# A change to a kernel

A Trainium2 kernel in raw Bass. Each change is traced through the code before it is run; then its result is given, and at the end why.

## The kernel

This version passes the check below. Parts that the changes do not touch are left out, as marked.

~~~python
from contextlib import ExitStack
import concourse.bass as bass
import numpy as np
from concourse import mybir
P = 128
F32 = mybir.dt.float32
BF16 = mybir.dt.bfloat16
FP16 = mybir.dt.float16
I32 = mybir.dt.int32
U32 = mybir.dt.uint32
ALU = mybir.AluOpType
ACT = mybir.ActivationFunctionType
AX_X = mybir.AxisListType.X
DM = 512
DC = DM // P
HEADS = 16
KV = 4
G = HEADS // KV
DH = 128
HALF = DH // 2
SEQ = 512
NT = SEQ // P
SUB = 32
NSUB = P // SUB
EPS = 1e-5
GATE_NORM = 16.0
ROPE_THETA = 10000.0
HUGE = 3.0e38
NEG = -1.0e30
THREE = ((0, 0), (0, 1), (1, 0))
X_SCALE = 2.0 ** 10
W_SCALE = 2.0 ** 10
O_SCALE = 2.0 ** 8
def attention_phase(nc, x, w_q, w_k, w_v, w_o, consts, x2, acc, rows):
    B = x.shape[0]
    QK = (G + 1) * DH
    with ExitStack() as ctx:
        def sb(name, shape, dt=F32):
            return ctx.enter_context(nc.sbuf_tensor(name, shape, dt))
        def sem(name):
            return ctx.enter_context(nc.semaphore(name))
# ... lines 42 to 87 left out
        qkv_ps = ctx.enter_context(nc.psum_tensor("qkv_ps", [P, 2 * 512], F32))
        tr_ps = [ctx.enter_context(nc.psum_tensor(f"tr_ps{n}", [P, 512], F32)) for n in range(2)]
        score_ps = [ctx.enter_context(nc.psum_tensor(f"score_ps{n}", [P, 512], F32)) for n in range(2)]
        out_ps = ctx.enter_context(nc.psum_tensor("out_ps", [P, 512], F32))
        prob_ps = [out_ps, ctx.enter_context(nc.psum_tensor("prob_ps", [P, 512], F32))]
        loaded = sem("constants_loaded")
# ... lines 94 to 100 left out
        table_cleared = sem("table_cleared")
# ... lines 102 to 152 left out
        PROJECTION = (0, 1, 3, 2)
        ALL_LOADS = 16 * 5
# ... lines 155 to 158 left out
        STAGES = len(stage)
# ... lines 160 to 181 left out
        def _(sp):
            sp.dma_start(x_in[:], x[0].rearrange("(i p) d -> p i d", p=P)).then_inc(x_loaded, 16)
            sp.dma_start(rope[:], consts["rope"].rearrange("(i p) a d -> p i a d", p=P)).then_inc(loaded, 16)
            for to, name in ((ident, "ident"), (upto, "upto"), (beyond, "beyond"), (keep, "keep")):
                sp.dma_start(to[:], consts[name]).then_inc(loaded, 16)
            for n in range(DC):
                sp.dma_start(stage[n], w_q[n * P:(n + 1) * P, :]).then_inc(stage_loaded[n], 16)
            for n, w in ((DC, w_k), (DC + 1, w_v)):
                sp.dma_start(stage[n].rearrange("p (c n) -> p c n", c=DC), w.rearrange("(c p) n -> p c n", p=P)).then_inc(stage_loaded[n], 16)
            for n in range(DC):
                sp.wait_ge(w_low, min(n + 2, DC + 1))
                sp.dma_start(wo_stage[n].rearrange("p (h n) -> p h n", h=G),
                             w_o[n * G * DH:(n + 1) * G * DH, :].rearrange("(h p) n -> p h n", p=P)).then_inc(stage_loaded[n + 1], 16)
            sp.wait_ge(w_low, STAGES + DC)
            sp.dma_start(x_acc[:], x[0].rearrange("(i p) d -> p i d", p=P)).then_inc(acc_loaded, 16)
            T, cap = B * SEQ, capacity(B * SEQ)
            sp.dma_start(rows.rearrange("(e c) n -> e c n", c=cap),
                         consts["empty"].unsqueeze(0).to_broadcast([E_, cap, ROW])).then_inc(table_cleared, 16)
            sp.dma_start(acc[T:T + cap, :], consts["empty"][:, 0:DM]).then_inc(table_cleared, 16)
            def next_in(b):
                sp.wait_ge(xn_turned, NT * b)
                sp.dma_start(x_in[:], x[b].rearrange("(i p) d -> p i d", p=P)).then_inc(x_loaded, 16)
            def store(b):
                for n in range(2):
                    sp.wait_ge(x2_added[n], KV * (NT // 2) * (b + 1))
                sp.dma_start(x2[b].rearrange("(i p) d -> p i d", p=P), x_acc[:]).then_inc(x2_stored, 16)
            def next_acc(b):
                sp.wait_ge(x2_stored, 16 * b)
                sp.dma_start(x_acc[:], x[b].rearrange("(i p) d -> p i d", p=P)).then_inc(acc_loaded, 16)
            if B > 1:
                next_in(1)
            if B > 2:
                with sp.Fori(0, B - 2) as b:
                    next_in(b + 2)
                    store(b)
                    next_acc(b + 1)
            if B > 1:
                store(B - 2)
                next_acc(B - 1)
            store(B - 1)
            sp.wait_ge(x2_stored, 16 * B)
            sp.wait_ge(table_cleared, 32)
        @block.gpsimd
        def _(pool):
            pool.wait_ge(loaded, ALL_LOADS)
            def rope_sines(a, i):
                pool.wait_ge(qk_ready, a + 1)
# ... lines 229 to 823 left out
E_ = 32
GROUPS = 8
TOP_GROUPS = 3
K = 4
FF = 256
FC = FF // P
SH = 512
SC = SH // P
ROUTE_SCALE = 2.5
FAR = 1.0e6
PICKED = -1.0e30
H_SCALE = 2.0 ** 6
def capacity(tokens):
    return -(-5 * tokens // (4 * E_))
def slot_tiles(cap):
    n = -(-cap // P)
    assert cap % n == 0
    return n, cap // n
AT_TOKEN = DM
AT_WEIGHTS = DM + 1
AT_SLOTS = AT_WEIGHTS + K
ROW = DM + 16
SETS = 5
class Held:
    def __init__(self, nc, ctx, cap):
        n_ct, ct = slot_tiles(cap)
        def sb(name, shape, dt=F32):
            return ctx.enter_context(nc.sbuf_tensor("held_" + name, shape, dt))
        self.room = sb("expert_w", [P, SETS, 3, DC * FF])
        self.ident = sb("ident", [P, P])
        self.own = sb("own", [ct, n_ct, E_])
        self.up_loaded = [ctx.enter_context(nc.semaphore(f"expert_up_loaded{n}")) for n in range(SETS)]
        self.down_loaded = [ctx.enter_context(nc.semaphore(f"expert_down_loaded{n}")) for n in range(SETS)]
    def gate(self, n):
        return self.room[:, n, 0, :].rearrange("p (c i) -> p c i", c=DC)
    def up(self, n):
        return self.room[:, n, 1, :].rearrange("p (c i) -> p c i", c=DC)
    def down(self, n):
        return self.room[:, n, 2, :].rearrange("p (c d) -> p c d", c=FC)
    def tail_room(self, n):
        flat = self.room[:, SETS - 2:SETS, :, :].rearrange("p n m w -> p (n m w)")
        return flat[:, n * 4 * DM:(n + 1) * 4 * DM].rearrange("p (r d) -> p r d", d=DM)
def load_expert(eng, held, w_gate, w_up, w_down, e):
    n = e % SETS
    eng.dma_start(held.gate(n), w_gate[e].rearrange("(c p) i -> p c i", p=P)).then_inc(held.up_loaded[n], 16)
    eng.dma_start(held.up(n), w_up[e].rearrange("(c p) i -> p c i", p=P)).then_inc(held.up_loaded[n], 16)
    eng.dma_start(held.down(n), w_down[e].rearrange("(c p) d -> p c d", p=P)).then_inc(held.down_loaded[n], 16)
def routing_phase(nc, x2, router_w, e_bias, shared_gate, shared_up, shared_down, consts, acc_dram, rows_dram, held,
                  w_gate, w_up, w_down):
    B = x2.shape[0]
    T = B * SEQ
    cap = capacity(T)
    GE = E_ // GROUPS
    RING = 3
    PICK_STEPS = 19
    PLACE_STEPS = 9
    with ExitStack() as ctx:
        def sb(name, shape, dt=F32):
            return ctx.enter_context(nc.sbuf_tensor("r_" + name, shape, dt))
        def sem(name):
            return ctx.enter_context(nc.semaphore("r_" + name))
        ident = held.ident
        before = sb("before", [P, P])
        before_b = sb("before_b", [P, P], BF16)
        ones_b = sb("ones_b", [P, P], BF16)
# ... lines 889 to 891 left out
        first = sb("first", [P, E_])
        which = sb("which", [P, E_])
        lower = sb("lower", [P, GROUPS, GROUPS])
        token = sb("token", [P, T // P])
        raw = [held.tail_room(n) for n in range(3)]
        turned_w = [[sb(f"w_t{n}_{part}", [P, 4, DM], FP16) for part in ("high", "low")] for n in range(3)]
        sg, su, sd = turned_w
        xr = [sb(f"xr{n}", [P, NT, DM]) for n in range(RING)]
# ... lines 900 to 926 left out
        picked = sb("picked", [P, NT, E_])
# ... lines 928 to 931 left out
        over = sb("over", [P, NT, E_])
        slot = sb("slot", [P, NT, E_])
# ... lines 934 to 937 left out
        tr_ps = [ctx.enter_context(nc.psum_tensor(f"r_tr_ps{n}", [P, 512], F32)) for n in range(2)]
        gate_ps = [ctx.enter_context(nc.psum_tensor(f"r_gate_ps{n}", [P, 512], F32)) for n in range(2)]
        up_ps = [ctx.enter_context(nc.psum_tensor(f"r_up_ps{n}", [P, 512], F32)) for n in range(2)]
        down_ps = gate_ps
        lg_ps = ctx.enter_context(nc.psum_tensor("r_lg_ps", [P, NT, E_], F32))
        pos_ps = ctx.enter_context(nc.psum_tensor("r_pos_ps", [P, NT, E_], F32))
        loaded = sem("loaded")
        cast = sem("cast")
        rw_turned = sem("rw_turned")
# ... lines 947 to 950 left out
        w_ready = sem("w_ready")
# ... lines 952 to 960 left out
        base_stored = sem("base_stored")
# ... lines 962 to 973 left out
        places_done = sem("places_done")
        place_step = sem("place_step")
        slots_step = sem("slots_step")
        slots_ready = sem("slots_ready")
        rest_cleared = sem("rest_cleared")
        token_copied = sem("token_copied")
        scattered = sem("scattered")
        ALL_LOADS = 16 * 9
        ONE_SCATTER = 16 * NT * K
        block = ctx.enter_context(nc.Block())
        @block.sync
        def _(sp):
            def load_x(b):
                sp.dma_start(xr[b % RING][:], x2[b].rearrange("(i p) d -> p i d", p=P)).then_inc(x_loaded[b % RING], 16)
            load_x(0)
            for to, name in ((ident, "ident"), (before, "before")):
                sp.dma_start(to[:], consts[name]).then_inc(loaded, 16)
            for to, w in zip(raw, (shared_gate, shared_up, shared_down)):
                sp.dma_start(to, w.rearrange("(r p) n -> p r n", p=P)).then_inc(shared_loaded, 16)
            sp.dma_start(rw[:], router_w).then_inc(loaded, 16)
            sp.dma_start(bias[:], e_bias.partition_broadcast(P)).then_inc(loaded, 16)
            sp.dma_start(first[:], consts["first"].partition_broadcast(P)).then_inc(loaded, 16)
            sp.dma_start(which[:], consts["which"].partition_broadcast(P)).then_inc(loaded, 16)
            sp.dma_start(lower[:], consts["lower"].partition_broadcast(P)).then_inc(loaded, 16)
            sp.dma_start(token[:], consts["token"]).then_inc(loaded, 16)
            sp.dma_start(held.own[:], consts["own"]).then_inc(loaded, 16)
            for b in range(1, min(RING, B)):
                load_x(b)
            for b in range(B):
                if b == max(B - 3, 0):
                    sp.wait_ge(w_ready, 12)
                    for e in range(SETS):
                        load_expert(sp, held, w_gate, w_up, w_down, e)
                sp.wait_ge(summed, NT * (b + 1))
                sp.dma_start(acc_dram[b * SEQ:(b + 1) * SEQ, :].rearrange("(i p) d -> p i d", p=P), xr[b % RING][:]).then_inc(base_stored, 16)
                if b + RING < B:
                    sp.wait_ge(base_stored, 16 * (b + 1))
                    load_x(b + RING)
            sp.wait_ge(base_stored, 16 * B)
        @block.gpsimd
        def _(pool):
            pool.wait_ge(loaded, ALL_LOADS)
            def y_low(b):
                for i in range(NT):
                    t = slice(i * P, (i + 1) * P)
                    if b >= 2:
                        pool.wait_ge(up_done, SC * (b - 1))
                    pool.wait_ge(y_high_ready, NT * b + i + 1)
                    nc.gpsimd.tensor_tensor(y_part[b % 2][1][:, :, t], y_t[:, :, t], y_part[b % 2][0][:, :, t],
                                            ALU.subtract).then_inc(y_low_ready, 1)
            def h_low(b, f):
                if b:
                    pool.wait_ge(down_done, NT * b)
                pool.wait_ge(h_high_ready, SC * b + f + 1)
                nc.gpsimd.tensor_tensor(h_part[1][:, f, :], h[:, f, :], h_part[0][:, f, :], ALU.subtract).then_inc(h_low_ready, 1)
            def copy_tokens(b):
                if b >= RING:
                    pool.wait_ge(scattered, ONE_SCATTER * (b - RING + 1))
                nc.gpsimd.tensor_copy(yn[b % RING][:, :, AT_TOKEN:AT_TOKEN + 1],
                                      token[:, b * NT:(b + 1) * NT].unsqueeze(2)).then_inc(token_copied, 1)
            def scatter(b, some):
                pool.wait_ge(rest_cleared, RING)
                pool.wait_ge(token_copied, b + 1)
                pool.wait_ge(yn_ready, NT * (b + 1))
                pool.wait_ge(slots_ready, b + 1)
                for n in some:
                    i, k = n // K, n % K
                    pool.indirect_dma_start(rows_dram, bass.IndirectOffsetOnAxis(ap=sk_i[:, i, k:k + 1], axis=0),
                                            yn[b % RING][:, i, :], None, bounds_check=E_ * cap - 1,
                                            oob_is_err=False).then_inc(scattered, 16)
            for n in range(RING):
                nc.gpsimd.memset(yn[n][:, :, AT_SLOTS + K:ROW], 0.0).then_inc(rest_cleared, 1)
            y_low(0)
            for b in range(B):
                if b < B - 1:
                    y_low(b + 1)
                copy_tokens(b)
                h_low(b, 0)
                scatter(b, range(0, 3))
                h_low(b, 1)
                scatter(b, range(3, 9))
                h_low(b, 2)
                scatter(b, range(9, 10))
                h_low(b, 3)
                scatter(b, range(10, NT * K))
            pool.wait_ge(scattered, ONE_SCATTER * B)
# ... lines 1060 to 1143 left out
        def _(pe):
# ... lines 1145 to 1176 left out
            def places(b):
                pe.wait_ge(picks_ready, b + 1)
                if b:
                    pe.wait_ge(place_step, PLACE_STEPS * b)
                for i in range(NT):
                    nc.tensor.matmul(pos_ps[:, i, :], before_b[:], picked_b[:, i, :], start=True, stop=False)
                    for other in range(i):
                        nc.tensor.matmul(pos_ps[:, i, :], ones_b[:], picked_b[:, other, :], start=False, stop=False)
                    ins = nc.tensor.matmul(pos_ps[:, i, :], ones_b[:], seen_b[:], start=False, stop=True)
                ins.then_inc(places_done, 1)
            def gate_up(b, f):
                m = SC * b + f
                if f < 2:
                    if b:
                        pe.wait_ge(summed, NT * b - 1 + f)
                        pe.wait_ge(h_step, 2 * SC * b)
                else:
                    pe.wait_ge(h_step, 2 * (m - 1))
                pe.wait_ge(y_low_ready, NT * (b + 1))
                for w, ps, done in ((sg, gate_ps, gate_done), (su, up_ps, up_done)):
                    for d in range(DC):
                        for n, (y_, w_) in enumerate(THREE):
                            ins = nc.tensor.matmul(ps[f % 2][:], w[w_][:, d, f * P:(f + 1) * P], y_part[b % 2][y_][:, d, :],
                                                   start=(d == 0 and n == 0), stop=(d == DC - 1 and n == 2))
                    ins.then_inc(done, 1)
# ... lines 1202 to 1209 left out
            logits(0)
            pe.wait_ge(w_ready, 12)
            for b in range(B):
                gate_up(b, 0)
                if b + 1 < B:
                    turn(b + 1)
                if b:
# ... lines 1217 to 1236 left out
        def _(dve):
# ... lines 1238 to 1267 left out
            def step(ins):
                nonlocal steps
                steps += 1
                ins.then_inc(pick_step, 1)
                dve.wait_ge(pick_step, PICK_STEPS * now + steps)
            def tt(out, a, c, op):
                return nc.vector.tensor_tensor(out, a, c, op)
            def over_tiles(t):
                return t.unsqueeze(1).to_broadcast([P, NT, E_])
# ... lines 1277 to 1316 left out
            def count_picks(b):
                if b:
                    dve.wait_ge(places_done, b)
                step(nc.vector.tensor_reduce(picked[:], hot[:].rearrange("p i k e -> p i e k"), AX_X, ALU.add))
                nc.vector.tensor_copy(seen_b[:], seen[:])
                step(nc.vector.tensor_copy(picked_b[:], picked[:]))
                step(nc.vector.tensor_reduce(seen_now[:], picked[:].rearrange("p i e -> p e i"), AX_X, ALU.add))
                tt(seen[:], seen[:], seen_now[:], ALU.add).then_inc(picks_ready, 1)
            def placing(b):
                def step(ins, n):
                    ins.then_inc(place_step, 1)
                    dve.wait_ge(place_step, PLACE_STEPS * b + n)
                if b >= RING:
                    dve.wait_ge(scattered, ONE_SCATTER * (b - RING + 1))
                step(tt(prod[:], hot[:], score[:].unsqueeze(2).to_broadcast([P, NT, K, E_]), ALU.mult), 1)
                step(nc.vector.tensor_reduce(wk[:], prod[:], AX_X, ALU.add), 2)
                step(nc.vector.tensor_reduce(wsum[:], wk[:], AX_X, ALU.add), 3)
                step(nc.vector.tensor_scalar(wsum[:], wsum[:], 1e-20, None, ALU.add), 4)
                step(nc.vector.reciprocal(wsum[:], wsum[:]), 5)
                step(tt(wk[:], wk[:], wsum[:].unsqueeze(2).to_broadcast([P, NT, K]), ALU.mult), 6)
                nc.vector.tensor_scalar(yn[b % RING][:, :, AT_WEIGHTS:AT_WEIGHTS + K], wk[:], ROUTE_SCALE / (H_SCALE * W_SCALE),
                                        None, ALU.mult)
            def slots(b):
                def step(ins, n):
                    ins.then_inc(place_step, 1)
                    dve.wait_ge(place_step, PLACE_STEPS * b + n)
                dve.wait_ge(places_done, b + 1)
                if b:
                    dve.wait_ge(scattered, ONE_SCATTER * b)
                nc.vector.tensor_scalar(over[:], pos_ps[:], float(cap), FAR, ALU.is_ge, ALU.mult)
                step(tt(slot[:], pos_ps[:], over_tiles(first[:]), ALU.add), 7)
                step(tt(slot[:], slot[:], over[:], ALU.add), 8)
                step(tt(prod[:], hot[:], slot[:].unsqueeze(2).to_broadcast([P, NT, K, E_]), ALU.mult), 9)
                sk = yn[b % RING][:, :, AT_SLOTS:AT_SLOTS + K]
                nc.vector.tensor_reduce(sk, prod[:], AX_X, ALU.add).then_inc(slots_step, 1)
                dve.wait_ge(slots_step, b + 1)
                nc.vector.tensor_copy(sk_i[:], sk).then_inc(slots_ready, 1)
            def silu_product(b, f):
                m = SC * b + f
                dve.wait_ge(sig_ready, m + 1)
                nc.vector.tensor_tensor(sig[:, f % 2, :], sig[:, f % 2, :], gate_ps[f % 2][:], ALU.mult).then_inc(h_step, 1)
                dve.wait_ge(h_step, 2 * m + 1)
                dve.wait_ge(up_done, m + 1)
                if b:
                    dve.wait_ge(h_low_ready, SC * b)
                nc.vector.scalar_tensor_tensor(out=h[:, f, :], in0=sig[:, f % 2, :], scalar=O_SCALE / (X_SCALE * W_SCALE) ** 2,
                                               in1=up_ps[f % 2][:], op0=ALU.mult, op1=ALU.mult).then_inc(h_step, 1)
# ... lines 1364 to 1391 left out
            for b in range(B):
                if b:
                    placing(b)
                silu_product(b, 0)
                if b:
                    slots(b)
                else:
                    picks(0)
# ... lines 1400 to 1405 left out
                if not b:
                    placing(0)
                    slots(0)
                if b + 1 < B:
                    group_scores(b + 1)
                    best_groups(b + 1)
                silu_product(b, 2)
# ... lines 1413 to 1416 left out
                    count_picks(b + 1)
                for i in range(NT):
                    residual(b, i)
def expert_phase(nc, T, w, rows_dram, acc_dram, out, held):
    cap = capacity(T)
    n_ct, ct = slot_tiles(cap)
    XS = 4
    w_gate, w_up, w_down = w
    out_rows = out.rearrange("b t d -> (b t) d")
    with ExitStack() as ctx:
        def sb(name, shape, dt=F32):
            return ctx.enter_context(nc.sbuf_tensor("e_" + name, shape, dt))
        def sem(name):
            return ctx.enter_context(nc.semaphore("e_" + name))
        def sems(name, n):
            return [sem(f"{name}{i}") for i in range(n)]
        def banks(name):
            return [ctx.enter_context(nc.psum_tensor(f"e_{name}{n}", [P, 512], F32)) for n in range(2)]
        ident = held.ident
        mine = [sb(f"mine{n}", [ct, n_ct, K]) for n in range(XS)]
        share = [sb(f"share{n}", [ct, n_ct]) for n in range(XS)]
        goal = [sb(f"goal{n}", [ct, n_ct], I32) for n in range(XS)]
        xg = [sb(f"xg{n}", [ct, n_ct, ROW]) for n in range(XS)]
        yo = [sb(f"yo{n}", [ct, n_ct, DM]) for n in range(XS)]
        wg_part, wu_part, wd_part = ([[sb(f"{name}{n}_{part}", shape, FP16) for part in ("high", "low")] for n in range(2)]
# ... lines 1442 to 1455 left out
        mine_step = sem("mine_step")
        share_ready = sem("share_ready")
        added = sem("added")
        copied_out = sem("copied_out")
        turned = sem("turned")
        xp_ready = sem("xp_ready")
        gate_done = sem("gate_done")
# ... lines 1463 to 1465 left out
        down_done = sem("down_done")
        yo_ready = sem("yo_ready")
        ONE_ADD = 16 * n_ct
        def copy_half(eng, n):
            part = slice(n * T // 2, (n + 1) * T // 2)
            eng.dma_start(out_rows[part].rearrange("(p r) d -> p (r d)", p=P),
                          acc_dram[part].rearrange("(p r) d -> p (r d)", p=P)).then_inc(copied_out, 16)
        block = ctx.enter_context(nc.Block())
        @block.sync
        def _(sp):
            def load_x(e):
                if e >= XS:
                    sp.wait_ge(turned, n_ct * (e - XS + 1))
                    sp.wait_ge(share_ready, e - XS + 1)
                sp.dma_start(xg[e % XS][:], rows_dram[e * cap:(e + 1) * cap, :].rearrange("(j p) d -> p j d", p=ct)).then_inc(x_loaded[e % XS], 16)
            for e in range(XS):
                load_x(e)
            for e in range(XS, E_):
                if e >= SETS:
                    sp.wait_ge(w_low, 3 * (e - SETS + 1))
                    load_expert(sp, held, w_gate, w_up, w_down, e)
                load_x(e)
            sp.wait_ge(added, ONE_ADD * E_)
            copy_half(sp, 0)
            sp.wait_ge(copied_out, 32)
        @block.gpsimd
        def _(pool):
            def weigh(e):
                n = e % XS
                pool.wait_ge(x_loaded[n], 16 * (e // XS + 1))
                if e >= XS:
                    pool.wait_ge(yo_ready, n_ct * (e - XS + 1))
                    pool.wait_ge(added, ONE_ADD * (e - XS + 1))
                for j in range(n_ct):
                    ins = nc.gpsimd.tensor_scalar(mine[n][:, j, :], xg[n][:, j, AT_SLOTS:AT_SLOTS + K], held.own[:, j, e:e + 1], None,
                                                  ALU.is_equal)
                ins.then_inc(mine_step, 1)
                pool.wait_ge(mine_step, 3 * e + 1)
                nc.gpsimd.tensor_tensor(mine[n][:], mine[n][:], xg[n][:, :, AT_WEIGHTS:AT_WEIGHTS + K], ALU.mult).then_inc(mine_step, 1)
                pool.wait_ge(mine_step, 3 * e + 2)
                nc.gpsimd.tensor_tensor(mine[n][:, :, 0:2], mine[n][:, :, 0:2], mine[n][:, :, 2:4], ALU.add).then_inc(mine_step, 1)
                pool.wait_ge(mine_step, 3 * e + 3)
                nc.gpsimd.tensor_tensor(share[n][:].unsqueeze(2), mine[n][:, :, 0:1], mine[n][:, :, 1:2], ALU.add)
                nc.gpsimd.tensor_copy(goal[n][:].unsqueeze(2), xg[n][:, :, AT_TOKEN:AT_TOKEN + 1]).then_inc(share_ready, 1)
            def add(e):
                n = e % XS
                pool.wait_ge(share_ready, e + 1)
                if e:
                    pool.wait_ge(added, ONE_ADD * e)
                pool.wait_ge(yo_ready, n_ct * (e + 1))
                for j in range(n_ct):
                    pool.indirect_dma_start(acc_dram, bass.IndirectOffsetOnAxis(ap=goal[n][:, j:j + 1], axis=0), yo[n][:, j, :], None,
                                            bounds_check=T + cap - 1, oob_is_err=True, compute_op=ALU.add).then_inc(added, 16)
            for e in range(2):
                weigh(e)
            for e in range(E_):
                if e + 2 < E_:
                    weigh(e + 2)
                add(e)
            pool.wait_ge(added, ONE_ADD * E_)
        @block.scalar
        def _(act):
            act.preload_act_table_set("sigmoid_and_others")
            def up_high(e):
                act.wait_ge(held.up_loaded[e % SETS], 32 * (e // SETS + 1))
                if e >= 2:
                    act.wait_ge(up_done, e - 1)
                for whole, part in ((held.gate(e % SETS), wg_part), (held.up(e % SETS), wu_part)):
                    nc.scalar.activation(part[e % 2][0][:], whole, ACT.Copy, scale=W_SCALE).then_inc(w_high, 1)
            def down_high(e):
                act.wait_ge(held.down_loaded[e % SETS], 16 * (e // SETS + 1))
                if e >= 2:
                    act.wait_ge(down_done, n_ct * (e - 1))
                nc.scalar.activation(wd_part[e % 2][0][:], held.down(e % SETS), ACT.Copy, scale=W_SCALE).then_inc(w_high, 1)
            def copy_turned(e):
                for j in range(n_ct):
                    act.wait_ge(turned, n_ct * e + j + 1)
                    nc.scalar.activation(xp_t[e % 2][0][:, :, j * ct:(j + 1) * ct],
                                         tr_ps[j % 2][:, 0:DC * ct].rearrange("p (c t) -> p c t", c=DC),
                                         ACT.Copy, scale=X_SCALE).then_inc(x_high_ready, 1)
            def copy_down(e):
                act.wait_ge(share_ready, e + 1)
                if e >= XS:
                    act.wait_ge(added, ONE_ADD * (e - XS + 1))
                for j in range(n_ct):
                    act.wait_ge(down_done, n_ct * e + j + 1)
                    nc.scalar.activation(yo[e % XS][:, j, :], down_ps[j % 2][0:ct, :], ACT.Copy,
                                         scale=share[e % XS][:, j:j + 1]).then_inc(yo_ready, 1)
            up_high(0)
            copy_turned(0)
            for e in range(E_):
                down_high(e)
                if e + 1 < E_:
                    up_high(e + 1)
                    copy_turned(e + 1)
                act.wait_ge(gate_done, e + 1)
                if e >= 2:
                    act.wait_ge(h_step, 2 * (e - 1))
                nc.scalar.activation(sig[e % 2][:], by_chunk(gate_ps[e % 2]), ACT.Sigmoid,
                                     scale=1.0 / (X_SCALE * W_SCALE)).then_inc(sig_ready, 1)
                if e:
                    copy_down(e - 1)
                act.wait_ge(h_step, 2 * (e + 1))
                nc.scalar.copy(h_part[e % 2][0][:], h[e % 2][:]).then_inc(h_high_ready, 1)
            copy_down(E_ - 1)
            act.wait_ge(added, ONE_ADD * E_)
            copy_half(act, 1)
            act.wait_ge(copied_out, 32)
        @block.vector
        def _(dve):
            def low(part, whole, scale):
                return nc.vector.scalar_tensor_tensor(out=part[1], in0=whole, scalar=scale, in1=part[0], op0=ALU.mult,
                                                      op1=ALU.subtract)
            def up_low(e):
                if e >= 2:
                    dve.wait_ge(up_done, e - 1)
                for m, (whole, part) in enumerate(((held.gate(e % SETS), wg_part), (held.up(e % SETS), wu_part))):
                    dve.wait_ge(w_high, 3 * e + m + 1)
                    low([t[:] for t in part[e % 2]], whole, W_SCALE).then_inc(w_low, 1)
            def down_low(e):
                if e >= 2:
                    dve.wait_ge(down_done, n_ct * (e - 1))
                dve.wait_ge(w_high, 3 * e + 3)
                low([t[:] for t in wd_part[e % 2]], held.down(e % SETS), W_SCALE).then_inc(w_low, 1)
            def x_low(e):
                for j in range(n_ct):
                    dve.wait_ge(x_high_ready, n_ct * e + j + 1)
                    low([t[:, :, j * ct:(j + 1) * ct] for t in xp_t[e % 2]],
                        tr_ps[j % 2][:, 0:DC * ct].rearrange("p (c t) -> p c t", c=DC), X_SCALE).then_inc(xp_ready, 1)
            up_low(0)
            x_low(0)
            for e in range(E_):
                down_low(e)
                if e + 1 < E_:
                    up_low(e + 1)
                    x_low(e + 1)
                dve.wait_ge(sig_ready, e + 1)
                nc.vector.tensor_tensor(sig[e % 2][:], sig[e % 2][:], by_chunk(gate_ps[e % 2]), ALU.mult).then_inc(h_step, 1)
                dve.wait_ge(h_step, 2 * e + 1)
                dve.wait_ge(up_done, e + 1)
                nc.vector.scalar_tensor_tensor(out=h[e % 2][:], in0=sig[e % 2][:], scalar=H_SCALE / (X_SCALE * W_SCALE) ** 2,
                                               in1=by_chunk(up_ps[e % 2]), op0=ALU.mult, op1=ALU.mult).then_inc(h_step, 1)
                dve.wait_ge(h_high_ready, e + 1)
                nc.vector.tensor_tensor(h_part[e % 2][1][:], h[e % 2][:], h_part[e % 2][0][:], ALU.subtract).then_inc(h_low_ready, 1)
        @block.tensor
        def _(pe):
            def turn(e):
                n = e % XS
                pe.wait_ge(x_loaded[n], 16 * (e // XS + 1))
                for j in range(n_ct):
                    if n_ct * e + j >= 2:
                        pe.wait_ge(xp_ready, n_ct * e + j - 1)
                    for d in range(DC):
                        ins = nc.tensor.transpose(tr_ps[j % 2][:, d * ct:(d + 1) * ct], xg[n][:, j, d * P:(d + 1) * P],
                                                  ident[0:ct, 0:ct])
                    ins.then_inc(turned, 1)
            def gate_up(e):
                pe.wait_ge(xp_ready, n_ct * (e + 1))
                pe.wait_ge(w_low, 3 * e + 2)
                if e >= 2:
                    pe.wait_ge(h_step, 2 * (e - 1))
                for w_part, ps, done in ((wg_part, gate_ps, gate_done), (wu_part, up_ps, up_done)):
                    for f in range(FC):
                        for d in range(DC):
                            for m, (x_, w_) in enumerate(THREE):
                                ins = nc.tensor.matmul(ps[e % 2][:, f * cap:(f + 1) * cap], w_part[e % 2][w_][:, d, f * P:(f + 1) * P],
                                                       xp_t[e % 2][x_][:, d, :], start=(d == 0 and m == 0),
                                                       stop=(d == DC - 1 and m == 2))
                    ins.then_inc(done, 1)
            def down(e):
                pe.wait_ge(h_low_ready, e + 1)
                pe.wait_ge(w_low, 3 * e + 3)
                for j in range(n_ct):
                    if n_ct * e + j >= 2:
                        pe.wait_ge(yo_ready, n_ct * e + j - 1)
                    for f in range(FC):
                        for m, (h_, w_) in enumerate(THREE):
                            ins = nc.tensor.matmul(down_ps[j % 2][0:ct, :], h_part[e % 2][h_][:, f, j * ct:(j + 1) * ct],
                                                   wd_part[e % 2][w_][:, f, :], start=(f == 0 and m == 0),
                                                   stop=(f == FC - 1 and m == 2))
                    ins.then_inc(down_done, 1)
            turn(0)
            for e in range(E_):
                gate_up(e)
                if e + 1 < E_:
                    turn(e + 1)
                if e:
                    down(e - 1)
            down(E_ - 1)
# ... lines 1655 to 1665 left out
def host_constants2(T):
    cap = capacity(T)
    at = np.arange(P)
    c = host_constants()
    c["before"] = (at[:, None] < at[None, :]).astype(np.float32)
    c["first"] = (np.arange(E_) * cap).astype(np.float32)
    c["which"] = np.arange(E_).astype(np.float32)
    g = np.arange(GROUPS)
    c["lower"] = (g[None, :] < g[:, None]).astype(np.float32)
    c["token"] = (np.arange(T // P)[None, :] * P + at[:, None]).astype(np.float32)
    n_ct, ct = slot_tiles(cap)
    slot = np.arange(E_)[None, None, :] * cap + np.arange(n_ct)[None, :, None] * ct + np.arange(ct)[:, None, None]
    c["own"] = slot.astype(np.float32)
    empty = np.zeros((cap, ROW), np.float32)
    empty[:, AT_TOKEN] = T + np.arange(cap)
    empty[:, AT_SLOTS:AT_SLOTS + K] = -1.0
    c["empty"] = empty
    return c
def block_kernel(nc, a, consts, out):
    x = a["L0_attn_hidden_states"]
    B = x.shape[0]
    T = B * SEQ
    cap = capacity(T)
    def scratch(name, shape, dt=F32):
        return nc.dram_tensor(name, shape, dt, kind="Internal").ap()
    x2 = scratch("x2", [B, SEQ, DM])
    acc = scratch("acc", [B * SEQ + cap, DM])
    rows = scratch("rows", [E_ * cap, ROW])
    attention_phase(nc, x, a["L0_attn_Wq"], a["L0_attn_Wk"], a["L0_attn_Wv"], a["L0_attn_Wo"], consts, x2, acc, rows)
    with ExitStack() as ctx:
        held = Held(nc, ctx, cap)
        w = [a[f"L0_ffn_W_{name}"] for name in ("gate", "up", "down")]
        routing_phase(nc, x2, a["L0_ffn_router_w"], a["L0_ffn_e_bias"], a["L0_ffn_shared_gate"], a["L0_ffn_shared_up"],
                      a["L0_ffn_shared_down"], consts, acc, rows, held, *w)
        expert_phase(nc, T, w, rows, acc, out, held)
_INS = ["L0_attn_hidden_states", "L0_attn_Wq", "L0_attn_Wk", "L0_attn_Wv", "L0_attn_Wo", "L0_ffn_router_w",
        "L0_ffn_e_bias", "L0_ffn_W_gate", "L0_ffn_W_up", "L0_ffn_W_down", "L0_ffn_shared_gate", "L0_ffn_shared_up",
        "L0_ffn_shared_down"]
def kernel(**inputs):
# ... lines 1705 to 1707 left out
    arrays, ins, consts = {}, {}, {}
    for name in _INS:
        a = np.ascontiguousarray(inputs[name])
        arrays[f"in_{name}_dram"] = a
        ins[name] = nc.dram_tensor(f"in_{name}_dram", a.shape, mybir.dt.from_np(a.dtype), kind="ExternalInput").ap()
    shape = inputs["L0_attn_hidden_states"].shape
    for name, a in host_constants2(shape[0] * shape[1]).items():
        arrays[f"const_{name}_dram"] = a
        consts[name] = nc.dram_tensor(f"const_{name}_dram", a.shape, mybir.dt.from_np(a.dtype), kind="ExternalInput").ap()
    out = nc.dram_tensor("out_0_dram", shape, F32, kind="ExternalOutput").ap()
# ... lines 1718 to 1721 left out
~~~

## The check

Each version is built for the chip and then run in the instruction-level simulator with its race detector on. The run must end, and the outputs must be finite and agree with the reference within bounds. A version can fail by a data race, a semaphore race, a deadlock, NaN or inf, wrong values, a read of memory that it has not written, or a refusal by the build. The simulator fills memory that was never written with NaN and refuses most reads of bytes that still belong to an earlier tile.

## Change 1, to the kernel above

~~~diff
--- before.py
+++ after.py
@@ -31,7 +31,7 @@
 X_SCALE = 2.0 ** 10
 W_SCALE = 2.0 ** 10
 O_SCALE = 2.0 ** 8
-def attention_phase(nc, x, w_q, w_k, w_v, w_o, consts, x2, acc, rows):
+def attention_phase(nc, x, w_q, w_k, w_v, w_o, consts, x2, rows):
     B = x.shape[0]
     QK = (G + 1) * DH
     with ExitStack() as ctx:
@@ -194,10 +194,9 @@
                              w_o[n * G * DH:(n + 1) * G * DH, :].rearrange("(h p) n -> p h n", p=P)).then_inc(stage_loaded[n + 1], 16)
             sp.wait_ge(w_low, STAGES + DC)
             sp.dma_start(x_acc[:], x[0].rearrange("(i p) d -> p i d", p=P)).then_inc(acc_loaded, 16)
-            T, cap = B * SEQ, capacity(B * SEQ)
+            cap = capacity(B * SEQ)
             sp.dma_start(rows.rearrange("(e c) n -> e c n", c=cap),
                          consts["empty"].unsqueeze(0).to_broadcast([E_, cap, ROW])).then_inc(table_cleared, 16)
-            sp.dma_start(acc[T:T + cap, :], consts["empty"][:, 0:DM]).then_inc(table_cleared, 16)
             def next_in(b):
                 sp.wait_ge(xn_turned, NT * b)
                 sp.dma_start(x_in[:], x[b].rearrange("(i p) d -> p i d", p=P)).then_inc(x_loaded, 16)
@@ -220,7 +219,7 @@
                 next_acc(B - 1)
             store(B - 1)
             sp.wait_ge(x2_stored, 16 * B)
-            sp.wait_ge(table_cleared, 32)
+            sp.wait_ge(table_cleared, 16)
         @block.gpsimd
         def _(pool):
             pool.wait_ge(loaded, ALL_LOADS)
@@ -842,7 +841,9 @@
 AT_TOKEN = DM
 AT_WEIGHTS = DM + 1
 AT_SLOTS = AT_WEIGHTS + K
+AT_EMPTY = AT_SLOTS + K
 ROW = DM + 16
+NEAR = 2
 SETS = 5
 class Held:
     def __init__(self, nc, ctx, cap):
@@ -852,6 +853,7 @@
         self.room = sb("expert_w", [P, SETS, 3, DC * FF])
         self.ident = sb("ident", [P, P])
         self.own = sb("own", [ct, n_ct, E_])
+        self.filler = sb("filler", [ct, n_ct, E_])
         self.up_loaded = [ctx.enter_context(nc.semaphore(f"expert_up_loaded{n}")) for n in range(SETS)]
         self.down_loaded = [ctx.enter_context(nc.semaphore(f"expert_down_loaded{n}")) for n in range(SETS)]
     def gate(self, n):
@@ -868,7 +870,7 @@
     eng.dma_start(held.gate(n), w_gate[e].rearrange("(c p) i -> p c i", p=P)).then_inc(held.up_loaded[n], 16)
     eng.dma_start(held.up(n), w_up[e].rearrange("(c p) i -> p c i", p=P)).then_inc(held.up_loaded[n], 16)
     eng.dma_start(held.down(n), w_down[e].rearrange("(c p) d -> p c d", p=P)).then_inc(held.down_loaded[n], 16)
-def routing_phase(nc, x2, router_w, e_bias, shared_gate, shared_up, shared_down, consts, acc_dram, rows_dram, held,
+def routing_phase(nc, x2, router_w, e_bias, shared_gate, shared_up, shared_down, consts, out_rows, rows_dram, held,
                   w_gate, w_up, w_down):
     B = x2.shape[0]
     T = B * SEQ
@@ -893,6 +895,13 @@
         which = sb("which", [P, E_])
         lower = sb("lower", [P, GROUPS, GROUPS])
         token = sb("token", [P, T // P])
+        n_ct, ct = slot_tiles(cap)
+        nth = sb("nth", [P, ct])
+        assert n_ct * NEAR <= NT and NEAR * P - cap + 1 >= ct
+        free_b = sb("free_b", [P, n_ct * NEAR, E_], BF16)
+        reached = sb("reached", [P, n_ct * NEAR, E_])
+        within = held.room[:, SETS - 2:SETS, :, :].rearrange("p n m w -> p (n m w)").bitcast(BF16)[:, 0:n_ct * NEAR * E_ * ct].rearrange(
+            "p (i e r) -> p i e r", i=n_ct * NEAR, e=E_)
         raw = [held.tail_room(n) for n in range(3)]
         turned_w = [[sb(f"w_t{n}_{part}", [P, 4, DM], FP16) for part in ("high", "low")] for n in range(3)]
         sg, su, sd = turned_w
@@ -940,7 +949,10 @@
         up_ps = [ctx.enter_context(nc.psum_tensor(f"r_up_ps{n}", [P, 512], F32)) for n in range(2)]
         down_ps = gate_ps
         lg_ps = ctx.enter_context(nc.psum_tensor("r_lg_ps", [P, NT, E_], F32))
-        pos_ps = ctx.enter_context(nc.psum_tensor("r_pos_ps", [P, NT, E_], F32))
+        place_ps = ctx.enter_context(nc.psum_tensor("r_place_ps", [P, 512], F32))
+        pos_ps = place_ps[:, 0:NT * E_].rearrange("p (i e) -> p i e", e=E_)
+        free_ps = place_ps[:, NT * E_:2 * NT * E_].rearrange("p (i e) -> p i e", e=E_)[:, 0:n_ct * NEAR, :]
+        filler_ps = place_ps[0:ct, 2 * NT * E_:(2 * NT + n_ct * NEAR) * E_].rearrange("p (j e i) -> p j e i", e=E_, i=NEAR)
         loaded = sem("loaded")
         cast = sem("cast")
         rw_turned = sem("rw_turned")
@@ -974,11 +986,15 @@
         places_done = sem("places_done")
         place_step = sem("place_step")
         slots_step = sem("slots_step")
+        reached_ready = sem("reached_ready")
+        within_ready = sem("within_ready")
+        fillers_counted = sem("fillers_counted")
+        filler_ready = sem("filler_ready")
         slots_ready = sem("slots_ready")
         rest_cleared = sem("rest_cleared")
         token_copied = sem("token_copied")
         scattered = sem("scattered")
-        ALL_LOADS = 16 * 9
+        ALL_LOADS = 16 * 10
         ONE_SCATTER = 16 * NT * K
         block = ctx.enter_context(nc.Block())
         @block.sync
@@ -995,6 +1011,7 @@
             sp.dma_start(first[:], consts["first"].partition_broadcast(P)).then_inc(loaded, 16)
             sp.dma_start(which[:], consts["which"].partition_broadcast(P)).then_inc(loaded, 16)
             sp.dma_start(lower[:], consts["lower"].partition_broadcast(P)).then_inc(loaded, 16)
+            sp.dma_start(nth[:], consts["places"].partition_broadcast(P)).then_inc(loaded, 16)
             sp.dma_start(token[:], consts["token"]).then_inc(loaded, 16)
             sp.dma_start(held.own[:], consts["own"]).then_inc(loaded, 16)
             for b in range(1, min(RING, B)):
@@ -1002,10 +1019,11 @@
             for b in range(B):
                 if b == max(B - 3, 0):
                     sp.wait_ge(w_ready, 12)
+                    sp.wait_ge(fillers_counted, 1)
                     for e in range(SETS):
                         load_expert(sp, held, w_gate, w_up, w_down, e)
                 sp.wait_ge(summed, NT * (b + 1))
-                sp.dma_start(acc_dram[b * SEQ:(b + 1) * SEQ, :].rearrange("(i p) d -> p i d", p=P), xr[b % RING][:]).then_inc(base_stored, 16)
+                sp.dma_start(out_rows[b * SEQ:(b + 1) * SEQ, :].rearrange("(i p) d -> p i d", p=P), xr[b % RING][:]).then_inc(base_stored, 16)
                 if b + RING < B:
                     sp.wait_ge(base_stored, 16 * (b + 1))
                     load_x(b + RING)
@@ -1178,12 +1196,26 @@
                 pe.wait_ge(picks_ready, b + 1)
                 if b:
                     pe.wait_ge(place_step, PLACE_STEPS * b)
+                if b == 1:
+                    pe.wait_ge(filler_ready, 1)
                 for i in range(NT):
                     nc.tensor.matmul(pos_ps[:, i, :], before_b[:], picked_b[:, i, :], start=True, stop=False)
                     for other in range(i):
                         nc.tensor.matmul(pos_ps[:, i, :], ones_b[:], picked_b[:, other, :], start=False, stop=False)
                     ins = nc.tensor.matmul(pos_ps[:, i, :], ones_b[:], seen_b[:], start=False, stop=True)
+                if not b:
+                    for i in range(n_ct * NEAR):
+                        own = i // NEAR * NEAR
+                        for other in range(own, i):
+                            nc.tensor.matmul(free_ps[:, i, :], ones_b[:], free_b[:, other, :], start=(other == own), stop=False)
+                        ins = nc.tensor.matmul(free_ps[:, i, :], before_b[:], free_b[:, i, :], start=(i == own), stop=True)
                 ins.then_inc(places_done, 1)
+            def count_fillers():
+                pe.wait_ge(within_ready, n_ct * NEAR)
+                for i in range(n_ct * NEAR):
+                    for e in range(E_):
+                        ins = nc.tensor.matmul(filler_ps[:, i // NEAR, e, i % NEAR:i % NEAR + 1], within[:, i, e, :], ones_b[:, 0:1], start=True, stop=True)
+                ins.then_inc(fillers_counted, 1)
             def gate_up(b, f):
                 m = SC * b + f
                 if f < 2:
@@ -1210,6 +1242,8 @@
             logits(0)
             pe.wait_ge(w_ready, 12)
             for b in range(B):
+                if b == min(1, B - 1):
+                    count_fillers()
                 gate_up(b, 0)
                 if b + 1 < B:
                     turn(b + 1)
@@ -1318,6 +1352,8 @@
                 if b:
                     dve.wait_ge(places_done, b)
                 step(nc.vector.tensor_reduce(picked[:], hot[:].rearrange("p i k e -> p i e k"), AX_X, ALU.add))
+                if not b:
+                    nc.vector.tensor_scalar(free_b[:], picked[:, 0:n_ct * NEAR, :], -1.0, 1.0, ALU.mult, ALU.add)
                 nc.vector.tensor_copy(seen_b[:], seen[:])
                 step(nc.vector.tensor_copy(picked_b[:], picked[:]))
                 step(nc.vector.tensor_reduce(seen_now[:], picked[:].rearrange("p i e -> p e i"), AX_X, ALU.add))
@@ -1343,14 +1379,27 @@
                 dve.wait_ge(places_done, b + 1)
                 if b:
                     dve.wait_ge(scattered, ONE_SCATTER * b)
-                nc.vector.tensor_scalar(over[:], pos_ps[:], float(cap), FAR, ALU.is_ge, ALU.mult)
-                step(tt(slot[:], pos_ps[:], over_tiles(first[:]), ALU.add), 7)
+                nc.vector.tensor_scalar(over[:], pos_ps, float(cap), FAR, ALU.is_ge, ALU.mult)
+                step(tt(slot[:], pos_ps, over_tiles(first[:]), ALU.add), 7)
                 step(tt(slot[:], slot[:], over[:], ALU.add), 8)
                 step(tt(prod[:], hot[:], slot[:].unsqueeze(2).to_broadcast([P, NT, K, E_]), ALU.mult), 9)
                 sk = yn[b % RING][:, :, AT_SLOTS:AT_SLOTS + K]
                 nc.vector.tensor_reduce(sk, prod[:], AX_X, ALU.add).then_inc(slots_step, 1)
                 dve.wait_ge(slots_step, b + 1)
                 nc.vector.tensor_copy(sk_i[:], sk).then_inc(slots_ready, 1)
+            def fillers_within():
+                dve.wait_ge(w_ready, 12)
+                tt(reached[:], free_ps, free_b[:], ALU.add).then_inc(reached_ready, 1)
+                dve.wait_ge(reached_ready, 1)
+                for i in range(n_ct * NEAR):
+                    tt(within[:, i, :, :], reached[:, i, :].unsqueeze(2).to_broadcast([P, E_, ct]),
+                       nth[:].unsqueeze(1).to_broadcast([P, E_, ct]), ALU.is_le).then_inc(within_ready, 1)
+            def fillers():
+                dve.wait_ge(fillers_counted, 1)
+                nc.vector.tensor_reduce(held.filler[:], filler_ps, AX_X, ALU.add).then_inc(filler_ready, 1)
+                dve.wait_ge(filler_ready, 1)
+                for j in range(1, n_ct):
+                    nc.vector.tensor_scalar(held.filler[:, j, :], held.filler[:, j, :], float(j * NEAR * P), None, ALU.add)
             def silu_product(b, f):
                 m = SC * b + f
                 dve.wait_ge(sig_ready, m + 1)
@@ -1393,6 +1442,8 @@
                 if b:
                     placing(b)
                 silu_product(b, 0)
+                if b == min(1, B - 1):
+                    fillers()
                 if b:
                     slots(b)
                 else:
@@ -1406,6 +1457,7 @@
                 if not b:
                     placing(0)
                     slots(0)
+                    fillers_within()
                 if b + 1 < B:
                     group_scores(b + 1)
                     best_groups(b + 1)
@@ -1417,7 +1469,7 @@
                     count_picks(b + 1)
                 for i in range(NT):
                     residual(b, i)
-def expert_phase(nc, T, w, rows_dram, acc_dram, out, held):
+def expert_phase(nc, T, w, rows_dram, out, held):
     cap = capacity(T)
     n_ct, ct = slot_tiles(cap)
     XS = 4
@@ -1435,6 +1487,7 @@
         ident = held.ident
         mine = [sb(f"mine{n}", [ct, n_ct, K]) for n in range(XS)]
         share = [sb(f"share{n}", [ct, n_ct]) for n in range(XS)]
+        aim = [sb(f"aim{n}", [ct, n_ct]) for n in range(XS)]
         goal = [sb(f"goal{n}", [ct, n_ct], I32) for n in range(XS)]
         xg = [sb(f"xg{n}", [ct, n_ct, ROW]) for n in range(XS)]
         yo = [sb(f"yo{n}", [ct, n_ct, DM]) for n in range(XS)]
@@ -1456,7 +1509,6 @@
         mine_step = sem("mine_step")
         share_ready = sem("share_ready")
         added = sem("added")
-        copied_out = sem("copied_out")
         turned = sem("turned")
         xp_ready = sem("xp_ready")
         gate_done = sem("gate_done")
@@ -1466,10 +1518,6 @@
         down_done = sem("down_done")
         yo_ready = sem("yo_ready")
         ONE_ADD = 16 * n_ct
-        def copy_half(eng, n):
-            part = slice(n * T // 2, (n + 1) * T // 2)
-            eng.dma_start(out_rows[part].rearrange("(p r) d -> p (r d)", p=P),
-                          acc_dram[part].rearrange("(p r) d -> p (r d)", p=P)).then_inc(copied_out, 16)
         block = ctx.enter_context(nc.Block())
         @block.sync
         def _(sp):
@@ -1486,8 +1534,6 @@
                     load_expert(sp, held, w_gate, w_up, w_down, e)
                 load_x(e)
             sp.wait_ge(added, ONE_ADD * E_)
-            copy_half(sp, 0)
-            sp.wait_ge(copied_out, 32)
         @block.gpsimd
         def _(pool):
             def weigh(e):
@@ -1500,13 +1546,18 @@
                     ins = nc.gpsimd.tensor_scalar(mine[n][:, j, :], xg[n][:, j, AT_SLOTS:AT_SLOTS + K], held.own[:, j, e:e + 1], None,
                                                   ALU.is_equal)
                 ins.then_inc(mine_step, 1)
-                pool.wait_ge(mine_step, 3 * e + 1)
+                pool.wait_ge(mine_step, 4 * e + 1)
                 nc.gpsimd.tensor_tensor(mine[n][:], mine[n][:], xg[n][:, :, AT_WEIGHTS:AT_WEIGHTS + K], ALU.mult).then_inc(mine_step, 1)
-                pool.wait_ge(mine_step, 3 * e + 2)
+                pool.wait_ge(mine_step, 4 * e + 2)
                 nc.gpsimd.tensor_tensor(mine[n][:, :, 0:2], mine[n][:, :, 0:2], mine[n][:, :, 2:4], ALU.add).then_inc(mine_step, 1)
-                pool.wait_ge(mine_step, 3 * e + 3)
+                pool.wait_ge(mine_step, 4 * e + 3)
                 nc.gpsimd.tensor_tensor(share[n][:].unsqueeze(2), mine[n][:, :, 0:1], mine[n][:, :, 1:2], ALU.add)
-                nc.gpsimd.tensor_copy(goal[n][:].unsqueeze(2), xg[n][:, :, AT_TOKEN:AT_TOKEN + 1]).then_inc(share_ready, 1)
+                for j in range(n_ct):
+                    ins = nc.gpsimd.tensor_scalar(aim[n][:, j:j + 1], xg[n][:, j, AT_EMPTY:AT_EMPTY + 1], held.filler[:, j, e:e + 1],
+                                                  xg[n][:, j, AT_TOKEN:AT_TOKEN + 1], ALU.mult, ALU.add)
+                ins.then_inc(mine_step, 1)
+                pool.wait_ge(mine_step, 4 * e + 4)
+                nc.gpsimd.tensor_copy(goal[n][:], aim[n][:]).then_inc(share_ready, 1)
             def add(e):
                 n = e % XS
                 pool.wait_ge(share_ready, e + 1)
@@ -1514,8 +1565,8 @@
                     pool.wait_ge(added, ONE_ADD * e)
                 pool.wait_ge(yo_ready, n_ct * (e + 1))
                 for j in range(n_ct):
-                    pool.indirect_dma_start(acc_dram, bass.IndirectOffsetOnAxis(ap=goal[n][:, j:j + 1], axis=0), yo[n][:, j, :], None,
-                                            bounds_check=T + cap - 1, oob_is_err=True, compute_op=ALU.add).then_inc(added, 16)
+                    pool.indirect_dma_start(out_rows, bass.IndirectOffsetOnAxis(ap=goal[n][:, j:j + 1], axis=0), yo[n][:, j, :], None,
+                                            bounds_check=T - 1, oob_is_err=True, compute_op=ALU.add).then_inc(added, 16)
             for e in range(2):
                 weigh(e)
             for e in range(E_):
@@ -1568,9 +1619,6 @@
                 act.wait_ge(h_step, 2 * (e + 1))
                 nc.scalar.copy(h_part[e % 2][0][:], h[e % 2][:]).then_inc(h_high_ready, 1)
             copy_down(E_ - 1)
-            act.wait_ge(added, ONE_ADD * E_)
-            copy_half(act, 1)
-            act.wait_ge(copied_out, 32)
         @block.vector
         def _(dve):
             def low(part, whole, scale):
@@ -1670,6 +1718,7 @@
     c["before"] = (at[:, None] < at[None, :]).astype(np.float32)
     c["first"] = (np.arange(E_) * cap).astype(np.float32)
     c["which"] = np.arange(E_).astype(np.float32)
+    c["places"] = np.arange(slot_tiles(cap)[1]).astype(np.float32)
     g = np.arange(GROUPS)
     c["lower"] = (g[None, :] < g[:, None]).astype(np.float32)
     c["token"] = (np.arange(T // P)[None, :] * P + at[:, None]).astype(np.float32)
@@ -1677,7 +1726,7 @@
     slot = np.arange(E_)[None, None, :] * cap + np.arange(n_ct)[None, :, None] * ct + np.arange(ct)[:, None, None]
     c["own"] = slot.astype(np.float32)
     empty = np.zeros((cap, ROW), np.float32)
-    empty[:, AT_TOKEN] = T + np.arange(cap)
+    empty[:, AT_EMPTY] = 1.0
     empty[:, AT_SLOTS:AT_SLOTS + K] = -1.0
     c["empty"] = empty
     return c
@@ -1689,15 +1738,14 @@
     def scratch(name, shape, dt=F32):
         return nc.dram_tensor(name, shape, dt, kind="Internal").ap()
     x2 = scratch("x2", [B, SEQ, DM])
-    acc = scratch("acc", [B * SEQ + cap, DM])
     rows = scratch("rows", [E_ * cap, ROW])
-    attention_phase(nc, x, a["L0_attn_Wq"], a["L0_attn_Wk"], a["L0_attn_Wv"], a["L0_attn_Wo"], consts, x2, acc, rows)
+    attention_phase(nc, x, a["L0_attn_Wq"], a["L0_attn_Wk"], a["L0_attn_Wv"], a["L0_attn_Wo"], consts, x2, rows)
     with ExitStack() as ctx:
         held = Held(nc, ctx, cap)
         w = [a[f"L0_ffn_W_{name}"] for name in ("gate", "up", "down")]
         routing_phase(nc, x2, a["L0_ffn_router_w"], a["L0_ffn_e_bias"], a["L0_ffn_shared_gate"], a["L0_ffn_shared_up"],
-                      a["L0_ffn_shared_down"], consts, acc, rows, held, *w)
-        expert_phase(nc, T, w, rows, acc, out, held)
+                      a["L0_ffn_shared_down"], consts, out.rearrange("b t d -> (b t) d"), rows, held, *w)
+        expert_phase(nc, T, w, rows, out, held)
 _INS = ["L0_attn_hidden_states", "L0_attn_Wq", "L0_attn_Wk", "L0_attn_Wv", "L0_attn_Wo", "L0_ffn_router_w",
         "L0_ffn_e_bias", "L0_ffn_W_gate", "L0_ffn_W_up", "L0_ffn_W_down", "L0_ffn_shared_gate", "L0_ffn_shared_up",
         "L0_ffn_shared_down"]
~~~

### Trace

1. Hunks in order.
- `attention_phase`: `acc` and its clearing DMA go; the `table_cleared` wait drops from 32 to 16.
- New constants `AT_EMPTY` = 512+1+4+4 = 521 and `NEAR` = 2; new `held.filler` [ct, n_ct, 32].
- Routing SBUF: `nth`, `free_b`, `reached`, and `within`, a bf16 view of `held.room` sets 3 and 4; one new assert.
- PSUM: `place_ps`, one bank, holds `pos_ps` (columns 0-127), `free_ps` (128 on) and `filler_ps` (256 on).
- Semaphores `reached_ready`, `within_ready`, `fillers_counted`, `filler_ready`; `ALL_LOADS` = 160 with the `nth` load.
- SP waits on `fillers_counted` before expert loads; base rows go to `out_rows`.
- PE: `free_ps` matmuls in `places(0)`, a `filler_ready` wait in `places(1)`, `count_fillers`.
- DVE: `free_b`, `fillers_within`, `fillers`.
- Expert phase: `aim`, four `mine_step` counts per expert, scatter-add into `out_rows`, `copy_half` removed.
- Host: `places`; `empty` marks column 521.

2. Shapes. B is not printed. The assert `n_ct * NEAR <= NT` gives n_ct ≤ 2. With B = 8: T = 4096, cap = 160, n_ct = 2, ct = 80; 256 − 160 + 1 = 97 ≥ 80 holds. `2 * cap` ≤ 512 in the expert `gate_up` bounds cap at 256; B = 12 (cap 240, ct 120) would trip the assert. The trace uses B = 8. `filler_ps` ends at column (8+4)·32 = 384 ≤ 512. `within` needs 4·32·80 = 10240 bf16, and two sets hold 6·1024 fp32 = 12288 bf16. SBUF growth is about 1.3 KiB per partition; the total cannot be formed.

3. Counts. DMAs on `loaded`: ident, before, rw, bias, first, which, lower, nth, token, own = 10, which is 160. One DMA remains on `table_cleared`, so 16 is right. `weigh` increments `mine_step` four times per e, and the waits 4e+1 to 4e+4 match. `host_constants` is left out; whether `places` collides with a key there is not judged.

4. Is `free_b` ordered? The new `tensor_scalar` reads `picked` after `step(...)` waited on its reduce. Its reader on PE waits `picks_ready` ≥ 1, incremented by a later DVE instruction. The Trainium skill page "PSUM — Partial Sum Buffer" gives the VectorE queue as strict FIFO, and the `step` on the `picked_b` copy waits in between. The DVE read in `fillers_within` follows many such waits. Ordered.

5. Do the groups in one bank spoil each other? Per the same page, a first matmul clears written-bits over the whole bank but keeps data. `pos_ps` groups i = 0..3 finish before the `free_ps` groups. i = 0: one matmul, start true. i = 1: other = 0 with start true, then `before_b` with start false. i = 2 and 3 repeat this with own = 2. No two groups are open together. `count_fillers` writes single columns with start and stop true, 128 matmuls over 80 partitions; all columns 256-383 are written before `fillers` reduces them.

6. Bank collisions on `place_ps`.
- `slots(0)` and `fillers_within` read after `places_done` ≥ 1, now attached to the last `free_ps` matmul.
- `count_fillers` writes after `within_ready` ≥ 4, which follows `reached_ready`, the last DVE read of the bank, and `slots(0)` before it.
- `fillers` reads after `fillers_counted`.
- `places(1)` waits `filler_ready` ≥ 1, set by that reduce; `slots(1)` waits `places_done` ≥ 2.
Each hand-over has its own wait.

7. Does `within` overwrite live data? `tail_room(0..2)` covers the same 6144 words and holds `raw`. `fillers_within` opens with `dve.wait_ge(w_ready, 12)`, the same count SP uses before loading experts over `raw`. The readers of `raw` are left out. PE reads `within` after `within_ready`; SP overwrites it only after `fillers_counted` ≥ 1.

8. Is there a cycle? PE order: `gate_up(0,0)`, ..., `count_fillers`, `gate_up(1,0)`. `count_fillers` needs `fillers_within`, which needs `slots(0)` and so `places(0)`. In the passing code `gate_up(1,0)` waits `summed` ≥ 3, from `residual(0, i)`, which DVE issues after `slots(0)`; hence `places(0)` already lies before `gate_up(1,0)` on PE, inside trip 0. DVE `fillers` comes after `silu_product(1,0)`, which needs `gate_up(1,0)`, after `count_fillers`. `places(1)` waits `place_step` ≥ 9 and `filler_ready`. Its position is in lines left out; the printed `if b:` after `turn(b + 1)` starts that part. If `places(1)` sits in trip 1 after `gate_up(1,0)`, DVE reaches `fillers` needing only `sig_ready` and `up_done` for m = 4, and the wait is met. If it sat at the end of trip 0, PE would block on `filler_ready` before `count_fillers`: a deadlock. The printed lines do not show that. SP's wait falls at b = 5, long after; its earlier work does not depend on it.

9. The in-place offset: `tensor_scalar(held.filler[:, j, :], ...)` follows `dve.wait_ge(filler_ready, 1)` and carries no increment. Its reader is Pool in the next block; later waited DVE instructions and the block end lie between.

10. Values. `reached` = free tokens before plus own = inclusive count within a window of 256 tokens. `within[p,i,e,r]` = (reached ≤ r). Summed over both tiles this counts tokens with inclusive count ≤ r, which is the window index of the (r+1)-th free token. Adding j·256 places it in window j. So fillers are distinct tokens that did not pick e, provided a window has at least 80 free tokens. With about 32 picks per expert per 256 tokens this holds; with up to 176 picks it still does. Counts ≤ 256 and 0/1 operands are exact in bf16 and fp32.

11. `aim` = empty·filler + token. Empty rows have column 521 = 1 and column 512 = 0. Scattered rows have column 521 = 0 from `memset(yn[n][:, :, AT_SLOTS + K:ROW], 0.0)`, which starts at 521. Empty rows have slots −1, so `share` = 0 and `yo` = 0. The Trainium skill page "DMA: Bandwidth & Descriptors" requires unique indices within one accumulating scatter: real tokens picked e, fillers did not, and windows j = 0 and 1 are disjoint, so the two in-flight DMAs of one expert share no row. Between experts `pool.wait_ge(added, ONE_ADD * e)` orders them. The largest filler is below 512 ≤ T − 1.

12. Legality and neighbours. The Pool `tensor_scalar` takes two fp32 pointer scalars in SBUF, all from partition 0. `aim` is read after 4e+4; its rewrite at e+4 follows `added`, which follows `share_ready`. `share` has no increment of its own; `mine_step` and `share_ready` come from later Pool instructions on the same partitions, and complete only when all cores are done. `xg` is reloaded after `share_ready`, now later than the `aim` reads. DVE instructions take one PSUM input each. The removed `copied_out` waits guarded only the copy; SP and Pool still end on `added` ≥ ONE_ADD·32. Base rows finish at `base_stored` ≥ 16·B before the expert block.

13. Weighing. No printed line gives a certain fault. Residual risks, in order: the unseen place of `places(1)` (deadlock), a builder refusal of the one-column matmul or the two-pointer Pool instruction, and SBUF space. The riskiest new access is PE writing `filler_ps` in the bank DVE reads, closed by `pe.wait_ge(within_ready, n_ct * NEAR)` and `pe.wait_ge(filler_ready, 1)`. The version is expected to pass.

Verdict before the run: it passes the check (chance of passing: 66 in 100).

### Result

The version passed the check. It also gave the right result on a Trainium2 chip.

## Why change 1 passed

A near version failed with a data race:

~~~text
RaceCondition: Single-core race (core 0)
READ(out_0_dram) without proper synchronization with prior op WRITE(out_0_dram) that updates e_added to 48, but this READ only waited on e_added >= 32. Both are SDMA packets (numbered per (queue, engine) ring, over the whole run, in the order their producers registered them): prior is packet #130 on SWDGE queue 0 (qPoolDynamic) engine 0; current is packet #131 on SWDGE queue 0 (qPoolDynamic) engine 0: same ring (engine 0), but no packet from #130 up to (not including) #131 carries DMB, and a bit on the later packet itself orders nothing before it. Remedy: DMB on the earlier packet (or one betw [cut]
[cut]
~~~

From that version to this one (the hunks that bear on the fault; 3 others are left out):

~~~diff
--- before.py
+++ after.py
@@ -854,5 +854,5 @@
         self.ident = sb("ident", [P, P])
         self.own = sb("own", [ct, n_ct, E_])
-        self.filler = sb("filler", [ct, E_])
+        self.filler = sb("filler", [ct, n_ct, E_])
         self.up_loaded = [ctx.enter_context(nc.semaphore(f"expert_up_loaded{n}")) for n in range(SETS)]
         self.down_loaded = [ctx.enter_context(nc.semaphore(f"expert_down_loaded{n}")) for n in range(SETS)]
@@ -898,8 +898,9 @@
         n_ct, ct = slot_tiles(cap)
         nth = sb("nth", [P, ct])
-        free_b = sb("free_b", [P, NEAR, E_], BF16)
-        reached = sb("reached", [P, NEAR, E_])
-        within = held.room[:, SETS - 2, :, :].rearrange("p m w -> p (m w)").bitcast(BF16)[:, 0:NEAR * E_ * ct].rearrange(
-            "p (i e r) -> p i e r", i=NEAR, e=E_)
+        assert n_ct * NEAR <= NT and NEAR * P - cap + 1 >= ct
+        free_b = sb("free_b", [P, n_ct * NEAR, E_], BF16)
+        reached = sb("reached", [P, n_ct * NEAR, E_])
+        within = held.room[:, SETS - 2:SETS, :, :].rearrange("p n m w -> p (n m w)").bitcast(BF16)[:, 0:n_ct * NEAR * E_ * ct].rearrange(
+            "p (i e r) -> p i e r", i=n_ct * NEAR, e=E_)
         raw = [held.tail_room(n) for n in range(3)]
         turned_w = [[sb(f"w_t{n}_{part}", [P, 4, DM], FP16) for part in ("high", "low")] for n in range(3)]
@@ -1204,14 +1205,15 @@
                     ins = nc.tensor.matmul(pos_ps[:, i, :], ones_b[:], seen_b[:], start=False, stop=True)
                 if not b:
-                    for i in range(NEAR):
-                        for other in range(i):
-                            nc.tensor.matmul(free_ps[:, i, :], ones_b[:], free_b[:, other, :], start=(other == 0), stop=False)
-                        ins = nc.tensor.matmul(free_ps[:, i, :], before_b[:], free_b[:, i, :], start=(i == 0), stop=True)
+                    for i in range(n_ct * NEAR):
+                        own = i // NEAR * NEAR
+                        for other in range(own, i):
+                            nc.tensor.matmul(free_ps[:, i, :], ones_b[:], free_b[:, other, :], start=(other == own), stop=False)
+                        ins = nc.tensor.matmul(free_ps[:, i, :], before_b[:], free_b[:, i, :], start=(i == own), stop=True)
                 ins.then_inc(places_done, 1)
             def count_fillers():
-                pe.wait_ge(within_ready, NEAR)
-                for i in range(NEAR):
+                pe.wait_ge(within_ready, n_ct * NEAR)
+                for i in range(n_ct * NEAR):
                     for e in range(E_):
-                        ins = nc.tensor.matmul(filler_ps[:, e, i:i + 1], within[:, i, e, :], ones_b[:, 0:1], start=True, stop=True)
+                        ins = nc.tensor.matmul(filler_ps[:, i // NEAR, e, i % NEAR:i % NEAR + 1], within[:, i, e, :], ones_b[:, 0:1], start=True, stop=True)
                 ins.then_inc(fillers_counted, 1)
             def gate_up(b, f):
@@ -1396,4 +1398,7 @@
                 dve.wait_ge(fillers_counted, 1)
                 nc.vector.tensor_reduce(held.filler[:], filler_ps, AX_X, ALU.add).then_inc(filler_ready, 1)
+                dve.wait_ge(filler_ready, 1)
+                for j in range(1, n_ct):
+                    nc.vector.tensor_scalar(held.filler[:, j, :], held.filler[:, j, :], float(j * NEAR * P), None, ALU.add)
             def silu_product(b, f):
                 m = SC * b + f
@@ -1549,5 +1554,5 @@
                 nc.gpsimd.tensor_tensor(share[n][:].unsqueeze(2), mine[n][:, :, 0:1], mine[n][:, :, 1:2], ALU.add)
                 for j in range(n_ct):
-                    ins = nc.gpsimd.tensor_scalar(aim[n][:, j:j + 1], xg[n][:, j, AT_EMPTY:AT_EMPTY + 1], held.filler[:, e:e + 1],
+                    ins = nc.gpsimd.tensor_scalar(aim[n][:, j:j + 1], xg[n][:, j, AT_EMPTY:AT_EMPTY + 1], held.filler[:, j, e:e + 1],
                                                   xg[n][:, j, AT_TOKEN:AT_TOKEN + 1], ALU.mult, ALU.add)
                 ins.then_inc(mine_step, 1)
~~~

The weak place is `add(e)`. It issues `n_ct` accumulating scatters into `out_rows` with no wait between them; only `pool.wait_ge(added, ONE_ADD * e)` separates experts. The Trainium skill page "DMA: Bandwidth & Descriptors" states the rule: an accumulating DMA reads its destination and writes it later, and sharing a queue does not order two DMAs. The two scatters must therefore name disjoint rows. The original kernel had that from `empty[:, AT_TOKEN] = T + np.arange(cap)`.

Now empty slots aim at tokens that did not pick e. `own = i // NEAR * NEAR` gives each tile j its own window of 256 tokens, `float(j * NEAR * P)` offsets it, and `held.filler[:, j, e:e + 1]` selects it. The assert closes supply: an empty slot means at most `cap` − 1 picks, leaving `NEAR * P - cap + 1 >= ct` free tokens per window.

The near version read `held.filler[:, e:e + 1]` for both tiles, so a slot r empty in both aimed at one row. Its message fits `ONE_ADD` = 32: likely expert 1, where tile 0 raises `e_added` to 48 and tile 1 waited only for 32. Message and page agree. Both addends there are zero, so values on the chip would likely survive (not run).

The trace in hindsight. One detail of step 8 is false: it says DVE reaches `fillers` "needing only `sig_ready` and `up_done` for m = 4", but `silu_product(1, 0)` also runs `dve.wait_ge(h_low_ready, SC * b)`, a count of 4 that Pool reaches with `h_low(0, 0)` to `h_low(0, 3)`, so the verdict does not change. Step 11 decided it: "windows j = 0 and 1 are disjoint", the property the near version lacked. Step 13 ranked the `filler_ps` bank as riskiest; the scatter rows were the place that broke. Step 10 leaned on a typical pick rate; the assert gives at least 97 free tokens at cap 160 whenever a slot is empty. Step 2 guessed B = 8; the message's 32 and 48 fit n_ct = 2. Steps 7 and 8 rested on left-out lines, step 9 on the block end. The pass settles the place of `places(1)`, the one-column matmul, the two-pointer Pool instruction and SBUF space.

To carry over. When padding rows of an accumulating scatter are redirected from a spare region onto real output rows, check that the indices are distinct within each DMA and across all DMAs issued between two waits on the completion semaphore.
